# A change to a kernel

A Trainium2 kernel in raw Bass. Each change is traced through the code before it is run; then its result is given, and at the end why.

## The inputs

From the reference program:

~~~python
kernel_name = 'mk_xattn_ffn_d1_seqx_r2_bac3b0'
~~~

The reference program's inputs, by name, type and shape:

~~~text
x: float32 [8, 512, 512]
ctx_1024: float32 [8, 512, 512]
L0_xattn_W_proj: float32 [512, 512]
L0_xattn_b_proj: float32 [512]
L0_ffn_wf: float32 [512, 512]
L0_ffn_uf: float32 [512, 512]
L0_ffn_bf: float32 [512]
L0_ffn_wi: float32 [512, 512]
L0_ffn_ui: float32 [512, 512]
L0_ffn_bi: float32 [512]
L0_ffn_wc: float32 [512, 512]
L0_ffn_uc: float32 [512, 512]
L0_ffn_bc: float32 [512]
L0_ffn_wo: float32 [512, 512]
L0_ffn_uo: float32 [512, 512]
L0_ffn_bo: float32 [512]
L0_ffn_in_c: float32 [512]
~~~

## The kernel

This version passes the check below. Parts that the changes do not touch are left out, as marked.

~~~python
from contextlib import ExitStack
import concourse.bass as bass
from concourse import mybir
F32 = mybir.dt.float32
F32R = mybir.dt.float32r
ALU = mybir.AluOpType
ACT = mybir.ActivationFunctionType
P = 128
HEAD = 32
HPG = P // HEAD
WINDOW = 64
KEYS = P + 2 * WINDOW
EPS = 1e-5
NEG = -3.0e38
DMA = 16
def bass_xattn_ffn(nc, x, x_t, ctx_rows, ctx_t, w_proj, b_proj, w_gates, u_gates, biases, w_out, u_out, b_out, in_c,
                   out, x1_dram, x2_dram, x2t_dram, recip_dram):
    B, T, D = x.shape
    TT = T // P
    G = D // P
    SCALE = float(HEAD) ** -0.5
    NG = 3
    UNITS = NG * G
    TILES = B * TT
    SLOTS = TILES * G
    ALL_UNITS = B * UNITS
    KSTEPS = 2 * G
    KEY0 = [max(P * t - WINDOW, 0) for t in range(TT)]
    SEEN = [min(P * (t + 1) + WINDOW, T) - KEY0[t] for t in range(TT)]
    MASK0 = [WINDOW + KEY0[t] - (P * t - WINDOW) for t in range(TT)]
    MASKW = KEYS + 2 * WINDOW
    HALF_SEES = [[slice(max(P * t + WINDOW * (a - 1), 0) - KEY0[t], min(P * t + WINDOW * (a + 2), T) - KEY0[t])
                  for a in range(2)] for t in range(TT)]
    OWN0 = [P * t - KEY0[t] for t in range(TT)]
    BLK = 32
    SIDES = []
# ... lines 37 to 42 left out
    SIDE_Q = [slice(WINDOW if t == 0 else 0, WINDOW if t == TT - 1 else P) for t in range(TT)]
    FIRST_CELL = G * TT + 3
    OWN_BANKS = FIRST_CELL + 1
    WHOLE = OWN_BANKS // G
    SENT = 2 * TT + 1
    FIRST_TWO = G * SENT
    TURNED_X = SENT + 2
    XR = 4
    PAIR = 2
    MOVED = [j for j in range(SENT - 1, TILES) if j % TT < TT - 1]
    def moved(n):
        return sum(j < n for j in MOVED)
    def moves_landed(n):
        return DMA * (P // BLK) * moved(n)
    def by_tensor(n):
        return n - moved(n)
    chunks = [(gt, u, k) for gt in range(NG) for u in (1, 0) for k in range(0, G, PAIR)]
    NCH = len(chunks)
    cell_order = [(u, k) for u in range(2) for k in range(G)]
    cell_order += [(u, G + k) for u in range(2) for k in range(G)]
    cell_order += [(u, k) for u in range(2, UNITS - 1) for k in range(KSTEPS)]
    cell_order += [(UNITS - 1, G + k) for k in range(G)] + [(UNITS - 1, k) for k in range(G)]
    state_read = max(j for j, (_, part) in enumerate(cell_order) if part >= G)
    orders = [[(u, k) for u in range(UNITS) for k in range(G)]] + [cell_order] * (B - 1)
    first_of = [{u: min(j for j, (v, _) in enumerate(o) if v == u) for u in range(UNITS)} for o in orders]
    last_of = [{u: max(j for j, (v, _) in enumerate(o) if v == u) for u in range(UNITS)} for o in orders]
    products = [(b, j) for b in range(B) for j in range(len(orders[b]))]
    PER_SLOT = [len(o) // (TT * G) for o in orders]
    def v_loads(i):
        if G * i >= OWN_BANKS:
            return 1 + (i % TT > 0) + (i % TT < TT - 1)
        return 2
    steps = []
    cells_done = 0
    gates_due = []
    renewals = []
    late = []
    def cells(n):
        nonlocal cells_done
        for b, j in products[cells_done:cells_done + n]:
            u, _ = orders[b][j]
            steps.append(("cell", (b, j)))
            if j == last_of[b][u]:
                steps.append(("gate", UNITS * b + u))
                gates_due.append((cells_done + products[cells_done:].index((b, j)), ("blend", UNITS * b + u)))
            if b > 0 and j == state_read:
                renewals.extend(("state", G * b + m) for m in range(G - 1))
        cells_done += min(n, len(products) - cells_done)
    def gates(ago=0):
        steps.extend(late)
        late.clear()
        while gates_due and cells_done - gates_due[0][0] > ago:
            _, (kind, unit) = gates_due.pop(0)
            steps.append((kind, unit))
            b, u = unit // UNITS, unit % UNITS
            if u == UNITS - 1 or (b == 0 and u % NG == NG - 1):
                late.append(("state", G * b + u // NG))
    def renew():
        steps.extend(renewals)
        renewals.clear()
    def tile_steps(kind, i):
        if 0 <= i < TILES:
            steps.append((kind, i))
    steps += [("load_x", 0), ("load_k", 0), ("load_x", 1), ("load_v", 0), ("load_x", 2)]
    steps += [("load_k", 1), ("load_v", 1)]
    steps += [("ln1", 0), ("ln1b", 0), ("bias", 0), ("query", 0), ("query_out", 0), ("ln1", 1)]
    steps += [("score", 0), ("score", 1), ("exp", 0), ("recip", 0)]
    SPLIT_AT = {1: [0], 2: [1], G: [2, 3], 2 * G: [4, 5, 6], 3 * G: [7, 8, 9], 4 * G: [10, 11]}
    LOAD_AT = {0: [0, 1, 2], 1: [3], G - 1: [4], G: [5], G + 2: [6], G + 3: [7], 2 * G + 2: [8], 2 * G + 3: [9],
               3 * G: [10], 3 * G + 1: [11]}
    STATE_CHUNKS = [max(c for c in range(NCH) if chunks[c][:2] == (gt, 1)) for gt in range(NG)]
    row_at = {G + 1: 0, 3 * G + 1: 1, 4 * G + 1: 2}
    n = 0
    while cells_done < len(products):
        i, s = n // G, n % G
        if n >= FIRST_TWO:
            both = [m for m in (n, n + 1) if m < SLOTS]
            ahead = [m for m in (n + 2, n + 3) if m < SLOTS]
            steps.extend(("turn", m) for m in both)
            if s == 0:
                tile_steps("ln1", i + 2)
            cells(2)
            if s == 0 and i + 1 < TURNED_X:
                tile_steps("query", i + 1)
            if s == 2 and i - 1 not in MOVED:
                tile_steps("turn2", i - 1)
            gates(2)
            steps.extend(("score", m) for m in ahead[:1])
            if s == 2 and i - 1 not in MOVED:
                tile_steps("turn2_lo", i - 1)
            steps.extend(("score", m) for m in ahead[1:])
            if s == 0:
                tile_steps("load_k", i + 1)
                tile_steps("load_v", i + 1)
                tile_steps("query_out" if i + 1 < TURNED_X else "load_q", i + 1)
            else:
                tile_steps("load_x", i + 3)
            steps.extend(("exp", m) for m in ahead)
            steps.extend(("value", m) for m in both)
            if s == 0:
                tile_steps("proj", i - 1)
            else:
                tile_steps("mult", i)
            gates()
            renew()
            cells(3)
            steps.extend(("recip", m) for m in ahead[:1])
            if s == 0:
                tile_steps("resid", i - 1)
                tile_steps("stat2", i - 1)
            else:
                tile_steps("halves", i)
            steps.extend(("recip", m) for m in ahead[1:])
            if s == 0:
                tile_steps("send", i)
            steps.extend(("sides", m) for m in ahead[:1])
            if s == 0 and i + 1 >= TURNED_X:
                tile_steps("query_norm", i + 1)
            gates()
            cells(7)
            if s == 0:
                tile_steps("ln2b", i - 1)
            else:
                if i - 1 in MOVED:
                    tile_steps("turn2", i - 1)
                    tile_steps("turn2_lo", i - 1)
                if i + 2 < TILES:
                    steps.append(("norm_rows", i))
                tile_steps("bias", i + 2)
            gates(3)
            steps.extend(("sides", m) for m in ahead[1:])
            renew()
            n += 2
            if n == SLOTS + G:
                steps.append(("load_out", 0))
            continue
        steps.extend(("load_w", c) for c in LOAD_AT.get(n, []))
        early = n <= FIRST_CELL
        if s == 1 and early:
            tile_steps("resid", i - 1)
        if n - 1 in row_at:
            steps.append(("column", row_at[n - 1]))
        if n < SLOTS:
            steps.append(("turn", n))
        if s == 1 and early:
            tile_steps("stat2", i - 1)
            steps.extend(("rest", c) for c in SPLIT_AT.get(n - 1, [])[1:2])
        if s == 3 and early:
            tile_steps("ln1", i + 2)
        if early:
            steps.append(("exp", n + 1))
        else:
            cells(2)
            if s > 0:
                tile_steps((None, "query", "turn2", "spread")[s], (None, i + 1, i - 1, i)[s])
        if n + 2 < SLOTS:
            steps.append(("score", n + 2))
        if s == 1:
            tile_steps("ln2b", i - 1)
        if s == 3 and i >= WHOLE:
            tile_steps("mult", i)
        if early:
            tile_steps(("proj", "query", "turn2", "spread")[s], (i - 1, i + 1, i - 1, i)[s])
        elif n + 1 < SLOTS:
            steps.append(("exp", n + 1))
        if s == 1:
            tile_steps("query_out", i + 1)
        if n < SLOTS:
            steps.append(("value", n))
        if n in row_at:
            steps.append(("row", row_at[n]))
        gates()
        if n - 1 in row_at:
            steps.append(("column_sum", row_at[n - 1]))
        if s == 2:
            steps.extend(("rest", c) for c in SPLIT_AT.get(n - 2, [])[2:3])
        if n + 1 < SLOTS:
            steps.append(("recip", n + 1))
            if n + 1 >= OWN_BANKS:
                steps.append(("sides", n + 1))
        if s == 0:
            tile_steps("ln1b", i + 1)
            steps.extend(("rest", c) for c in SPLIT_AT.get(n, [])[0:1])
            tile_steps("bias", i + 1)
            if not early:
                tile_steps("proj", i - 1)
                tile_steps("resid", i - 1)
                tile_steps("stat2", i - 1)
            if i + 2 < SENT:
                tile_steps("load_k", i + 2)
            tile_steps("load_v", i + 1) if i > 0 else None
        if n == FIRST_TWO - 3:
            tile_steps("load_k", SENT)
        if s == 2:
            tile_steps("load_x", i + 3)
            if not early:
                tile_steps("ln1", i + 2)
        if s == 3 and early:
            tile_steps("mult", i)
        if s == 3 and i >= WHOLE:
            tile_steps("halves", i)
        if n == FIRST_TWO - 1:
# ... lines 245 to 255 left out
        if n >= FIRST_CELL:
            cells(PER_SLOT[min((n - FIRST_CELL) // (TT * G), B - 1)] - 2)
        renew()
        n += 1
# ... lines 260 to 264 left out
    RING = 8
# ... lines 266 to 272 left out
    HALF = D // 2
    H_RING = 6
    with ExitStack() as ctx:
        def sb(name, shape, dt):
            return ctx.enter_context(nc.sbuf_tensor(name, shape, dt))
        def pb(name):
            return ctx.enter_context(nc.psum_tensor(name, [P, 512], F32))
        def sem(name):
            return ctx.enter_context(nc.semaphore(name))
        gate_w = sb("gate_w", [P, NG, 2, 2, G, D], F32R)
        state = sb("state", [P, G, T], F32)
        with nc.sbuf_tensor("early_w", [P, 2 * G, D], F32) as early_w:
            raw_w = [early_w[:, k:k + PAIR, :] for k in range(0, 2 * G, PAIR)]
        RAW = len(raw_w)
# ... lines 287 to 316 left out
        MEAN, RSTD = HPG * G, HPG * G + 6
# ... lines 318 to 352 left out
        masked = sem("masked"); inverted = sem("inverted"); inv_turned = sem("inv_turned"); padded = sem("padded"); banks_zero = sem("banks_zero"); turned_b = sem("turned_b"); cleared = sem("cleared")
        attn_t = sem("attn_t"); x1_done = sem("x1_done")
        stat2 = sem("stat2"); aggr2 = sem("aggr2"); var2 = sem("var2"); x2_done = sem("x2_done"); x2_lo = sem("x2_lo"); x2_blocks = sem("x2_blocks")
        in_gate = sem("in_gate"); kept = sem("kept"); cell = sem("cell"); c_lo = sem("c_lo")
        bias_half = sem("bias_half"); c0_zero = sem("c0_zero"); c0_lo = sem("c0_lo")
        column_turned = sem("column_turned"); column_sum = sem("column_sum"); biased = sem("biased")
        out_lo = sem("out_lo"); emptied_ps = sem("emptied_ps"); last_summed = sem("last_summed")
        q_ready = sem("q_ready"); expd = sem("expd"); turned_a = sem("turned_a"); recip_out = sem("recip_out")
        attn_round = sem("attn_round"); wp_hi = sem("wp_hi")
        x2_hi = sem("x2_hi"); w_hi = sem("w_hi"); gated = sem("gated"); c_hi = sem("c_hi")
# ... lines 363 to 388 left out
        score_at = [KEYS * (n % 2) if n >= FIRST_TWO + 2 else 0 for n in range(SLOTS)]
        key_home = [i % 2 if i < SENT else 0 for i in range(TILES)]
        ps_ring = ps_a + [ps_v, ps_m] + ps_g
        block = ctx.enter_context(nc.Block())
        def need(eng, s, n):
            if n > 0:
                eng.wait_ge(s, n)
        @block.sync
        def _(sp):
# ... lines 398 to 402 left out
            def load_x1(first, last):
                for o in range(first, last):
                    b, t = outs[o]
                    sp.dma_start(x1_ring[o % X1_RING], x1_rows[TT * b + t]).then_inc(x1_in[o % X1_RING], DMA)
            for kind, i in steps:
# ... lines 408 to 412 left out
                if kind == "load_k":
                    need(sp, scored, G * (i if i >= SENT else i - 1))
                    sp.dma_start(keys[:, key_home[i], :, 0:SEEN[t]], k_cols[b, :, :, KEY0[t]:KEY0[t] + SEEN[t]])\
                      .then_inc(k_in[key_home[i]], DMA)
                if kind == "load_v":
# ... lines 418 to 420 left out
                    if G * i < OWN_BANKS:
                        sp.dma_start(values[0:SEEN[t] - P, i % 2, 1], ctx_rows[b, own + P:own + SEEN[t], :])\
                          .then_inc(v_in[i % 2], DMA)
                    if G * i >= OWN_BANKS and t > 0:
                        sp.dma_start(values[0:WINDOW, i % 2, 1], ctx_rows[b, own - WINDOW:own, :])\
                          .then_inc(v_in[i % 2], DMA)
                    if G * i >= OWN_BANKS and t < TT - 1:
                        sp.dma_start(values[WINDOW:P, i % 2, 1], ctx_rows[b, own + P:own + P + WINDOW, :])\
                          .then_inc(v_in[i % 2], DMA)
# ... lines 430 to 436 left out
                if kind == "ln2b":
                    sp.wait_ge(x1_done, i + 1)
                    sp.dma_start(x1_rows[i], xr[:, i % XR, :]).then_inc(x1_out[i % XR], DMA)
                    if i in MOVED:
# ... lines 441 to 450 left out
                if kind == "send":
                    sent = i - SENT
                    sp.wait_ge(inv_turned, sent + 1)
                    sp.dma_start(recip_dram[i].rearrange("c (a j) -> a c j", j=HEAD), invsum_t[:, :])\
                      .then_inc(recip_sent, DMA)
                    sp.wait_ge(recip_sent, DMA * (sent + 1))
                    sp.wait_ge(spread, SENT)
                    sp.wait_ge(attn_split, i - WHOLE)
                    rows = recip_dram[i, 0:HPG * G, :].rearrange("(h g) q -> h (g q)", h=HPG)
                    sp.dma_start(recip_row, rows.unsqueeze(1).to_broadcast([HPG, HEAD, D])).then_inc(recip_in, DMA)
                if kind == "norm_rows":
                    sp.wait_ge(recip_sent, DMA * (i - SENT + 1))
                    sp.wait_ge(x2_turned, by_tensor(i))
                    if i - 1 in MOVED:
                        sp.wait_ge(x2_lo, i)
                    sp.wait_ge(q_ready, i + 2)
                    for a, row in enumerate((MEAN + 2 * (i % 2), RSTD + i % 2)):
                        sp.dma_start(norm_rows[:, a, :], recip_dram[i, row, :].partition_broadcast(P))                          .then_inc(norm_in, DMA)
                if kind == "load_q":
                    sp.wait_ge(scored, G * i)
                    sp.dma_start(queries[:, :, :], x_cols[b, :, :, t * P:(t + 1) * P]).then_inc(xt_in, DMA)
                if kind == "turn2" and b < B - 2:
                    sp.wait_ge(x2_lo, i + 1)
                    sp.dma_start(x2t_dram[b, :, :, :, t * P:(t + 1) * P],
                                 x2t[b % 2][:, :, :, t * P:(t + 1) * P].bitcast(F32)).then_inc(x2t_out[b % 2], DMA)
# ... lines 476 to 487 left out
            def reload(b):
                for part in range(2):
                    sp.dma_start(x2t_home[b][:, part].bitcast(F32), x2t_dram[b, :, part]).then_inc(x2t_in[b], DMA)
# ... lines 491 to 501 left out
            for o in range(len(outs)):
                if o >= 1:
                    b, t = outs[o - 1]
                    sp.wait_ge(summed, o)
                    sp.dma_start(out_rows[TT * b + t], h_ring[(o - 1) % H_RING]).then_inc(stored[(o - 1) % H_RING], DMA)
                    load_x1(o - 1 + X1_RING, min(o + X1_RING, len(outs)))
                if o == 2 * TT + 1:
                    sp.wait_ge(out_sum, 3 * TT)
# ... lines 510 to 519 left out
                sp.wait_ge(stored[r], DMA * (len(range(r, len(outs), H_RING)) + (r == last % H_RING)))
        @block.gpsimd
        def _(pool):
            pool.memset(ident[:, :], 0.0).then_inc(consts, 1)
            pool.memset(mask[:, :], 0.0).then_inc(consts, 1)
            pool.memset(half[:, :], -0.5).then_inc(consts, 1)
            pool.wait_ge(consts, 3)
            pool.affine_select(out=ident[:, :], in_=ident[:, :], compare_op=ALU.not_equal, fill=1.0,
                               base=0, pattern=[[-1, P]], channel_multiplier=1).then_inc(consts, 1)
            pool.affine_select(out=mask[:, :], in_=mask[:, :], compare_op=ALU.is_ge, fill=NEG,
                               base=-WINDOW, pattern=[[1, MASKW]], channel_multiplier=-1).then_inc(consts, 1)
            pool.wait_ge(consts, 5)
            pool.affine_select(out=mask[:, :], in_=mask[:, :], compare_op=ALU.is_ge, fill=NEG,
                               base=3 * WINDOW, pattern=[[-1, MASKW]], channel_multiplier=1).then_inc(consts, 1)
            for kind, i in steps:
                if kind == "ln1":
                    pool.wait_ge(var1, i + 1)
                    pool.tensor_tensor(rs1[:, i % 2:i % 2 + 1], ve1[:, i % 2:i % 2 + 1], half[:, :], ALU.pow)\
                        .then_inc(rstd1, 1)
                if kind == "bias":
                    if i < TURNED_X:
                        pool.wait_ge(ln1, i + 1)
                    else:
                        pool.wait_ge(stat1, i + 1)
                    if i == 0:
                        pool.wait_ge(bp_in, DMA)
                    pool.tensor_tensor(xr[:, i % XR, :], xr[:, i % XR, :], bp_row[:, :], ALU.add).then_inc(xr_ready, 1)
                if kind == "rest":
                    gt, u, k0 = chunks[i]
                    for k in range(k0, k0 + PAIR):
                        pool.wait_ge(w_hi, PAIR * i + k - k0 + 1)
                        pool.tensor_tensor(gate_w[:, gt, u, 1, k, :], raw_w[i % RAW][:, k - k0, :],
                                           gate_w[:, gt, u, 0, k, :].bitcast(F32), ALU.subtract).then_inc(w_lo, 1)
                if kind == "split_proj":
                    for k in range(i, i + PAIR):
                        pool.wait_ge(wp_hi, k + 1)
                        pool.tensor_tensor(proj_w[:, 1, k, :], wp[:, k, :], proj_w[:, 0, k, :].bitcast(F32),
                                           ALU.subtract).then_inc(wp_lo, 1)
                if kind == "halves":
                    pool.wait_ge(attn_round, i - WHOLE + 1)
                    need(pool, projected, i)
                    pool.tensor_tensor(attn_lo[:, :, :], attn if i < SENT else recip[:, :, :], attn_hi[:, :, :].bitcast(F32), ALU.subtract)\
                        .then_inc(attn_split, 1)
                if kind == "recip" and i < G * SENT:
                    pool.wait_ge(inverted, i + 1)
                    need(pool, spread, i // G)
                    pool.tensor_copy(recip[:, i % G, :].rearrange("p (h d) -> p h d", h=HPG),
                                     inv_rows[:, :, i % G].unsqueeze(2).to_broadcast([P, HPG, HEAD]))\
                        .then_inc(inv, 1)
                if kind == "stat2":
                    pool.wait_ge(var2, i + 1)
                    pool.tensor_tensor(rs2[:, i % 2:i % 2 + 1], ve2[:, i % 2:i % 2 + 1], half[:, :], ALU.pow)\
                        .then_inc(rstd2, 1)
            for o in range(len(outs) - 1):
                pool.wait_ge(tanhed, o + 1)
                pool.wait_ge(x1_in[o % X1_RING], DMA * (o // X1_RING + 1))
                row = h_ring[o % H_RING]
                pool.tensor_tensor(row, row, x1_ring[o % X1_RING], ALU.add).then_inc(summed, 1)
        @block.tensor
        def _(pe):
            def product(ps, lhs, rhs, start, stop):
                pe.matmul(ps, lhs[0], rhs[0], start=start, stop=False)
                pe.matmul(ps, lhs[0], rhs[1], start=False, stop=False)
                return pe.matmul(ps, lhs[1], rhs[0], start=False, stop=stop)
            pe.wait_ge(consts, 4)
            for kind, i in steps:
                if kind == "query":
                    pe.wait_ge(ln1, i + 1)
                    need(pe, q_ready, i)
                    if i > SENT:
                        pe.wait_ge(x2_lo, i - 2)
                        pe.wait_ge(recip_out, SENT)
                    else:
                        need(pe, x1_done, i - 1)
                    for g in range(G):
                        mm = pe.transpose(ps_m[:, g * P:(g + 1) * P], xn[:, g * P:(g + 1) * P], ident[:, :])
                    mm.then_inc(q_turned, 1)
                if kind == "score":
                    tile, g = i // G, i % G
                    if g == 0:
                        pe.wait_ge(k_in[key_home[tile]], DMA * key_home[:tile + 1].count(key_home[tile]))
                        pe.wait_ge(q_ready, tile + 1)
                    if i >= FIRST_TWO + 2:
                        pe.wait_ge(masked, HPG * (i - i % 2))
                        pe.wait_ge(turned_a, i - i % 2)
                    else:
                        need(pe, masked, HPG * i)
                        if i - 2 >= OWN_BANKS:
                            pe.wait_ge(turned_a, i - 1)
                    if i == 0:
                        pe.wait_ge(banks_zero, HPG)
                    for a in range(2):
                        q, k = slice(WINDOW * a, WINDOW * (a + 1)), HALF_SEES[tile % TT][a]
                        for h in range(HPG):
                            rows = slice(HEAD * h, HEAD * (h + 1))
                            mm = pe.matmul(ps_a[h][q, score_at[i] + k.start:score_at[i] + k.stop], queries[rows, g, q],
                                           keys[rows, key_home[tile], g, k], start=True, stop=True)
                    mm.then_inc(scored, 1)
                if kind == "turn":
                    own = OWN0[i // G % TT]
                    if i < OWN_BANKS:
                        need(pe, turned_a, i)
                        need(pe, turned_b, i)
                        for c in range(2):
                            some = min(SEEN[i // G % TT] - c * P, P)
                            for h in range(HPG):
                                pe.wait_ge(expd, HPG * i + h + 1)
                                mm = pe.transpose(ps_g[c][0:some, h * P:(h + 1) * P],
                                                  probs[:, i % 2, h, c * P:c * P + some], ident[:, :])
                            mm.then_inc((turned, turned_2)[c], 1)
                        continue
                    if i >= FIRST_TWO:
                        pe.wait_ge(masked, HPG * (i - i % 2 + 2))
                    else:
                        pe.wait_ge(masked, HPG * (i + 1) + 1)
                    for h in range(HPG):
                        pe.wait_ge(expd, HPG * i + h + 1)
                        mm = pe.transpose(ps_turn[i][:, h * P:(h + 1) * P], probs[:, i % 2, h, own:own + P], ident[:, :])
                    mm.then_inc(turned, 1)
                if kind == "value":
                    tile, g = i // G, i % G
                    pe.wait_ge(turned_a, i + 1)
                    pe.wait_ge(turned_b, i + 1)
                    if g == 0:
                        pe.wait_ge(v_in[tile % 2], DMA * sum(v_loads(j) for j in range(tile % 2, tile + 1, 2)))
                        need(pe, attn_t, tile)
                    if i < OWN_BANKS:
                        for c in range(2):
                            some = min(SEEN[tile % TT] - c * P, P)
                            for h in range(HPG):
                                d = slice(g * P + HEAD * h, g * P + HEAD * (h + 1))
                                mm = pe.matmul(ps_v[HEAD * h:HEAD * (h + 1), g * P:(g + 1) * P],
                                               values[0:some, tile % 2, c, d], probs_t[0:some, HPG * c + h, :],
                                               start=(c == 0), stop=(c == 1))
                        mm.then_inc(valued, 1)
                        continue
                    for h in range(HPG):
                        d = slice(g * P + HEAD * h, g * P + HEAD * (h + 1))
                        pe.matmul(ps_v[HEAD * h:HEAD * (h + 1), g * P:(g + 1) * P], values[:, tile % 2, 0, d],
                                  own_home[i][:, h, :], start=True, stop=False)
                    side = SIDE_Q[tile % TT]
                    for h in range(HPG):
                        d = slice(g * P + HEAD * h, g * P + HEAD * (h + 1))
                        mm = pe.matmul(ps_v[HEAD * h:HEAD * (h + 1), g * P + side.start:g * P + side.stop],
                                       values[:, tile % 2, 1, d], side_home[i][:, h, side],
                                       start=False, stop=True)
                    mm.then_inc(valued, 1)
                if kind == "row":
                    pe.wait_ge(c0_lo, 1)
                    pe.wait_ge(w_lo, PAIR * (STATE_CHUNKS[i] + 1))
                    pe.wait_ge(q_ready, min(n for n in row_at if row_at[n] == i) // G + 2)
                    for k in range(G):
                        for part in range(2):
                            mm = pe.matmul(ps_m[0:HEAD, :], c0_cols[:, k, :], gate_w[:, i, 1, part, k, :],
                                           start=(k == 0 and part == 0), stop=(k == G - 1 and part == 1))
                    mm.then_inc(row_done, 1)
                if kind == "spread":
                    pe.wait_ge(inv, G * (i + 1))
                    need(pe, q_ready, min(i + 2, TILES))
                    need(pe, x2_lo, i)
                    for g in range(G):
                        mm = pe.transpose(ps_m[:, g * P:(g + 1) * P], recip[:, g, :], ident[:, :])
                    mm.then_inc(spread, 1)
                if kind == "proj":
                    need(pe, x2_lo, i)
                    if i == 0:
                        pe.wait_ge(wp_in, DMA)
                    if i < WHOLE:
                        pe.wait_ge(attn_t, i + 1)
                        for k in range(G):
                            mm = pe.matmul(ps_m[:, :], attn[:, k, :], wp[:, k, :], start=(k == 0), stop=(k == G - 1))
                    else:
                        pe.wait_ge(wp_lo, G)
                        pe.wait_ge(attn_split, i - WHOLE + 1)
                        if i + 1 >= SENT:
                            pe.wait_ge(q_ready, min(i + 3, TURNED_X))
                            pe.wait_ge(x2_lo, i)
                        for k in range(G):
                            mm = product(ps_m[:, :], (attn_hi[:, k, :], attn_lo[:, k, :]),
                                         (proj_w[:, 0, k, :], proj_w[:, 1, k, :]), k == 0, k == G - 1)
                    mm.then_inc(projected, 1)
                if kind == "turn2" and i not in MOVED:
                    pe.wait_ge(x2_done, i + 1)
                    need(pe, q_ready, min(i + 3, TURNED_X))
                    need(pe, column_turned, len([n for n in row_at if n < G * (i + 1) + 2]))
                    for k in range(G):
                        mm = pe.transpose(ps_m[:, k * P:(k + 1) * P], x2[:, k * P:(k + 1) * P], ident[:, :])
                    mm.then_inc(x2_turned, 1)
                if kind == "cell":
                    b, j = i
                    u, part = orders[b][j]
                    m, gt, k = u // NG, u % NG, part % G
                    if j == 0:
                        pe.wait_ge(w_lo, PAIR * NCH)
                        pe.wait_ge(turned_a, OWN_BANKS)
                        pe.wait_ge(turned_b, OWN_BANKS)
                        pe.wait_ge(x2_lo, TT * (b + 1))
                    if j == first_of[b][u]:
                        need(pe, gated, UNITS * b + u - 1)
                    if u == 0 and part >= G:
                        pe.wait_ge(c_lo, G * (b - 1) + k + 1)
                    if part < G:
                        moving = (x2t[b % 2][:, 0, k, :], x2t[b % 2][:, 1, k, :])
                    else:
                        moving = (state_hi[:, k, :], state_lo[:, k, :])
                    w = gate_w[:, gt, part // G, :, k, m * P:(m + 1) * P]
                    mm = product(ps_g[u % 2][:, :], (w[:, 0, :], w[:, 1, :]), moving, j == first_of[b][u], j == last_of[b][u])
                    if j == last_of[b][u]:
                        mm.then_inc(gate_sum, 1)
                    if b > 0 and j == state_read:
                        mm.then_inc(state_used, 1)
            for j, (b, t) in enumerate(items):
                ps = ps_ring[j % RING]
                if j == 0:
                    pe.wait_ge(out_lo, G)
                if j == 2:
                    pe.wait_ge(out_lo, 2 * G)
                    pe.wait_ge(c_lo, G * B)
                if j == RING - 2:
                    pe.wait_ge(gated, ALL_UNITS)
                if j >= RING:
                    pe.wait_ge(emptied_ps, empty_at[j - RING] + 1)
                if b != "base" and b < B - 2:
                    pe.wait_ge(x2t_in[b], 2 * DMA)
                cols = slice(t * P, (t + 1) * P)
                if j == len(items) - 1:
                    for c in range(2):
                        n = slice(HALF * c, HALF * (c + 1))
                        if c > 0:
                            pe.wait_ge(emptied_ps, empty_at[j + c - RING] + 1)
                        for k in range(G):
                            mm = product(ps_ring[(j + c) % RING][:, n], (x2t_home[b][:, 0, k, cols], x2t_home[b][:, 1, k, cols]),
                                         (wo_hi[:, k, n], wo_lo[:, k, n]), k == 0, k == G - 1)
                        mm.then_inc(out_sum, 1)
                    continue
                for k in range(G):
                    if b == "base":
                        mm = product(ps[:, :], (state_hi[:, k, cols], state_lo[:, k, cols]),
                                     (uo_hi[:, k, :], uo_lo[:, k, :]), k == 0, k == G - 1)
                    else:
                        mm = product(ps[:, :], (x2t_home[b][:, 0, k, cols], x2t_home[b][:, 1, k, cols]),
                                     (wo_hi[:, k, :], wo_lo[:, k, :]), k == 0, k == G - 1)
                mm.then_inc(out_sum, 1)
        @block.scalar
        def _(act):
            act.dma_start(c0[:, :], in_c).then_inc(c_in, DMA)
# ... lines 766 to 768 left out
            for kind, i in steps:
                if kind == "query_out":
                    act.wait_ge(q_turned, i + 1)
                    need(act, scored, G * i)
                    act.activation(queries[:, :, :], ps_m[:, :].rearrange("p (g q) -> p g q", g=G), ACT.Copy)\
                       .then_inc(q_ready, 1)
                if kind == "halve_c0":
                    act.wait_ge(c_in, DMA)
# ... lines 777 to 790 left out
                if kind == "spread":
                    act.wait_ge(spread, i + 1)
                    act.activation(attn, ps_m[:, :].rearrange("p (g q) -> p g q", g=G), ACT.Copy).then_inc(recip_out, 1)
                if kind == "halves":
                    act.wait_ge(attn_t, i + 1)
                    need(act, projected, i)
                    act.activation(attn_hi[:, :, :], attn if i < SENT else recip[:, :, :], ACT.Copy).then_inc(attn_round, 1)
                if kind == "split_proj":
                    if i == 0:
# ... lines 800 to 802 left out
                if kind == "turn2":
# ... lines 804 to 809 left out
                    act.wait_ge(x2_turned, by_tensor(i + 1))
                    if t == 0 and b >= 2:
                        act.wait_ge(gate_sum, UNITS * (b - 1))
                        act.wait_ge(x2t_out[b % 2], DMA * TT * (b // 2))
# ... lines 814 to 821 left out
                if kind == "gate":
# ... lines 823 to 828 left out
                    else:
                        need(act, cell, G * b + m)
                    act.activation(gate[:, min(gt, 1), :], ps_g[i % 2][:, :], ACT.Tanh,
                                   bias=(first_bias if b == 0 else bias)[:, gt, m:m + 1],
                                   scale=1.0 if gt == 0 else 0.5).then_inc(gated, 1)
# ... lines 834 to 853 left out
        def _(dve):
# ... lines 855 to 858 left out
            for kind, i in steps:
# ... lines 860 to 868 left out
                if kind == "ln1b":
                    r = i % 2
                    dve.wait_ge(rstd1, i + 1)
                    need(dve, q_turned, i)
                    if i > SENT:
                        dve.wait_ge(x2_turned, by_tensor(i - 2))
                    if i - 2 < WHOLE:
                        need(dve, projected, i - 1)
                    elif i <= SENT + 1:
                        dve.wait_ge(attn_split, i - 1 - WHOLE)
                    dve.tensor_scalar(xn[:, :], xr[:, i % XR, :], mv1[:, r, 0:1], rs1[:, r:r + 1],
                                      ALU.subtract, ALU.mult).then_inc(ln1, 1)
                if kind == "query_norm":
                    mean, rstd = [norm_rows[:, a, :].unsqueeze(1).to_broadcast([P, G, P]) for a in range(2)]
                    dve.wait_ge(xt_in, DMA * (i - TURNED_X + 1))
                    dve.wait_ge(norm_in, 2 * DMA * (i - TURNED_X + 1))
                    dve.tensor_tensor(queries[:, :, :], queries[:, :, :], mean, ALU.subtract).then_inc(centred, 1)
                    dve.wait_ge(centred, i - TURNED_X + 1)
                    dve.tensor_tensor(queries[:, :, :], queries[:, :, :], rstd, ALU.mult).then_inc(q_ready, 1)
                if kind == "score":
                    t = i // G % TT
# ... lines 890 to 893 left out
                    for h in range(HPG):
                        dve.tensor_tensor_reduce(probs[:, i % 2, h, 0:SEEN[t]],
                                                 ps_a[h][:, score_at[i]:score_at[i] + SEEN[t]],
                                                 mask[:, MASK0[t]:MASK0[t] + SEEN[t]], -SCALE, -NEG, ALU.add, ALU.min,
                                                 rowmin[:, i % 2, h:h + 1]).then_inc(masked, 1)
                if kind == "recip":
                    r, g = i // G % 2, i % G
                    dve.wait_ge(expd, HPG * (i + 1))
                    if i == 0:
                        dve.wait_ge(padded, 1)
                    need(dve, inv, min(i - G + 1, G * SENT))
                    need(dve, inv_turned, i // G - SENT)
                    dve.reciprocal(inv_rows[:, :, g], rowsum[:, r, g, :]).then_inc(inverted, 1)
                if kind == "send":
                    dve.wait_ge(inverted, G * (i + 1))
                    need(dve, recip_sent, DMA * (i - SENT))
                    dve.wait_ge(rstd1, min(i + 3, TILES))
                    dve.transpose(invsum_t[:, :], invsum[:, :]).then_inc(inv_turned, 1)
                if kind == "turn" and i < OWN_BANKS:
                    some = min(SEEN[i // G % TT] - P, P)
                    dve.wait_ge(turned_2, i + 1)
                    need(dve, valued, i)
# ... lines 916 to 931 left out
                if kind == "mult":
                    dve.wait_ge(valued, G * (i + 1))
                    if i < SENT:
                        dve.wait_ge(recip_out, i + 1)
                        dve.tensor_tensor(tile_row[:, :], ps_v[:, :], tile_row[:, :], ALU.mult).then_inc(attn_t, 1)
                    else:
                        dve.wait_ge(recip_in, DMA * (i - SENT + 1))
                        dve.tensor_tensor(recip_row, ps_v[:, :], recip_row, ALU.mult).then_inc(attn_t, 1)
                if kind == "resid":
                    row = xr[:, i % XR, :]
                    dve.wait_ge(projected, i + 1)
                    dve.wait_ge(xr_ready, i + 1)
                    dve.tensor_tensor(row, ps_m[:, :], row, ALU.add).then_inc(x1_done, 1)
                if kind == "stat2":
                    r = i % 2
                    row = xr[:, i % XR, :]
                    dve.wait_ge(x1_done, i + 1)
                    dve.bn_stats(st2[:, r, :], row).then_inc(stat2, 1)
                    dve.wait_ge(stat2, i + 1)
# ... lines 951 to 954 left out
                if kind == "ln2b":
                    r = i % 2
                    dve.wait_ge(rstd2, i + 1)
                    dve.wait_ge(q_turned, min(i + 3, TURNED_X))
                    need(dve, x2_turned, by_tensor(i))
                    if i + 2 >= TURNED_X:
                        dve.wait_ge(q_ready, min(i + 3, TILES))
                    dve.tensor_scalar(x2[:, :], xr[:, i % XR, :], mv2[:, r, 0:1], rs2[:, r:r + 1],
                                      ALU.subtract, ALU.mult).then_inc(x2_done, 1)
                if kind == "turn2" and i in MOVED:
                    b, t = i // TT, i % TT
                    dve.wait_ge(x2_moved, moves_landed(i + 1))
                    dve.transpose(x2[:, :].rearrange("p (k q) -> p k q", k=G),
                                  x2t[b % 2][:, 1, :, t * P:(t + 1) * P].bitcast(F32)).then_inc(x2_blocks, 1)
                if kind == ("turn2_lo" if isinstance(i, int) and i + 1 >= SENT else "turn2"):
                    b, t = i // TT, i % TT
                    cols = slice(t * P, (t + 1) * P)
                    dve.wait_ge(x2_hi, i + 1)
                    if i in MOVED:
                        dve.tensor_tensor(x2t[b % 2][:, 1, :, cols], x2[:, :].rearrange("p (k q) -> p k q", k=G),
                                          x2t[b % 2][:, 0, :, cols].bitcast(F32), ALU.subtract).then_inc(x2_lo, 1)
                        continue
                    dve.tensor_tensor(x2t[b % 2][:, 1, :, cols], ps_m[:, :].rearrange("p (k q) -> p k q", k=G),
                                      x2t[b % 2][:, 0, :, cols].bitcast(F32), ALU.subtract).then_inc(x2_lo, 1)
                if kind == "halve_c0":
                    dve.memset(c0_cols[:, :, :].bitcast(F32), 0.0).then_inc(c0_zero, 1)
# ... lines 981 to 1002 left out
                if kind == "blend":
                    b, m, gt = i // UNITS, i % UNITS // NG, i % NG
                    if gt == 1:
                        dve.wait_ge(gated, i + 1)
                        dve.scalar_tensor_tensor(out=gate[:, 0, :], in0=gate[:, 1, :], scalar=1.0, in1=gate[:, 0, :],
                                                 op0=ALU.add, op1=ALU.mult).then_inc(in_gate, 1)
                    if gt == 2 and b == 0:
                        dve.wait_ge(c_in, DMA)
                        dve.wait_ge(gated, i + 1)
# ... lines 1012 to 1017 left out
                        dve.tensor_tensor(state[:, m, :], gate[:, 1, :], gate[:, 0, :], ALU.add).then_inc(cell, 1)
                    if gt == 2 and b > 0:
                        dve.wait_ge(gated, i + 1)
                        dve.scalar_tensor_tensor(out=gate[:, 1, :], in0=gate[:, 1, :], scalar=1.0, in1=state[:, m, :],
# ... lines 1022 to 1065 left out
def kernel(x, ctx_1024, L0_xattn_W_proj, L0_xattn_b_proj, L0_ffn_wf, L0_ffn_uf, L0_ffn_bf, L0_ffn_wi,
# ... lines 1067 to 1070 left out
    def transposed(a):
        return np.ascontiguousarray(np.swapaxes(np.asarray(a), -1, -2))
    def columns(a):
        return np.ascontiguousarray(np.asarray(a).reshape(-1, P).T)
# ... lines 1075 to 1085 left out
    d = {n: nc.dram_tensor(n, a.shape, mybir.dt.from_np(a.dtype), kind="ExternalInput").ap()
         for n, a in arrays.items()}
    out = nc.dram_tensor("out", arrays["x"].shape, F32, kind="ExternalOutput").ap()
    x1_dram = nc.dram_tensor("x1_dram", arrays["x"].shape, F32, kind="Internal").ap()
    B, T, D = arrays["x"].shape
    x2_dram = nc.dram_tensor("x2_dram", (B * T // P, P, D), F32, kind="Internal").ap()
    recip_dram = nc.dram_tensor("recip_dram", (B * T // P, HEAD, P), F32, kind="Internal").ap()
    x2t_dram = nc.dram_tensor("x2t_dram", (B, P, 2, D // P, T), F32, kind="Internal").ap()
# ... lines 1094 to 1100 left out
~~~

## The check

Each version is built for the chip and then run in the instruction-level simulator with its race detector on. The run must end, and the outputs must be finite and agree with the reference within bounds. A version can fail by a data race, a semaphore race, a deadlock, NaN or inf, wrong values, a read of memory that it has not written, or a refusal by the build. The simulator fills memory that was never written with NaN and refuses most reads of bytes that still belong to an earlier tile. The race detector takes semaphore waits and drains, with what follows from them, as order. Queue order serves between TensorE's matmuls and transposes, except in the row-tile case below; on another engine it does not order a compute instruction's write after an earlier compute instruction's read, whatever the distance. It also counts as data races, when nothing orders them, two engines on one PSUM bank and 32-partition quadrant, reads included; two matmuls from different row tiles of one tiling mode into one bank and quadrant; and two Pool instructions in which different Q7 cores both read or both write the same 16 partitions, the cores being counted from each operand's start partition. A wait on an engine's compute instruction covers its earlier compute instructions. Most reads of SBUF or PSUM bytes last written under another tensor's name are refused, padding included.

## Change 1, to the kernel above

~~~diff
--- before.py
+++ after.py
@@ -122,8 +122,6 @@
             if s == 0:
                 tile_steps("ln1", i + 2)
             cells(2)
-            if s == 0 and i + 1 < TURNED_X:
-                tile_steps("query", i + 1)
             if s == 2 and i - 1 not in MOVED:
                 tile_steps("turn2", i - 1)
             gates(2)
@@ -134,7 +132,8 @@
             if s == 0:
                 tile_steps("load_k", i + 1)
                 tile_steps("load_v", i + 1)
-                tile_steps("query_out" if i + 1 < TURNED_X else "load_q", i + 1)
+                if i + 1 >= TURNED_X:
+                    tile_steps("load_q", i + 1)
             else:
                 tile_steps("load_x", i + 3)
             steps.extend(("exp", m) for m in ahead)
@@ -158,6 +157,9 @@
             steps.extend(("sides", m) for m in ahead[:1])
             if s == 0 and i + 1 >= TURNED_X:
                 tile_steps("query_norm", i + 1)
+            if s == 0 and i + 1 < TURNED_X:
+                tile_steps("query", i + 1)
+                tile_steps("query_out", i + 1)
             gates()
             cells(7)
             if s == 0:
@@ -587,8 +589,7 @@
                     pe.wait_ge(ln1, i + 1)
                     need(pe, q_ready, i)
                     if i > SENT:
-                        pe.wait_ge(x2_lo, i - 2)
-                        pe.wait_ge(recip_out, SENT)
+                        pe.wait_ge(x1_done, i - 1)
                     else:
                         need(pe, x1_done, i - 1)
                     for g in range(G):
@@ -692,7 +693,7 @@
                         pe.wait_ge(wp_lo, G)
                         pe.wait_ge(attn_split, i - WHOLE + 1)
                         if i + 1 >= SENT:
-                            pe.wait_ge(q_ready, min(i + 3, TURNED_X))
+                            pe.wait_ge(q_ready, min(i + 2, TURNED_X))
                             pe.wait_ge(x2_lo, i)
                         for k in range(G):
                             mm = product(ps_m[:, :], (attn_hi[:, k, :], attn_lo[:, k, :]),
~~~

### Trace

1. Hunks in order.
- Hunk 1: in the `n >= FIRST_TWO` branch, `("query", i + 1)` no longer follows `cells(2)`.
- Hunk 2: `query_out` leaves the slot after `load_v`; `load_q` stays there for `i + 1 >= TURNED_X`.
- Hunk 3: `query` and `query_out` return after `send`, `sides`, before `gates(); cells(7)`. These touch xn, ps_m, queries, q_turned, q_ready.
- Hunk 4: PE query with `i > SENT` waits `x1_done, i - 1` instead of `x2_lo, i - 2` and `recip_out, SENT`.
- Hunk 5: proj with `i + 1 >= SENT` waits q_ready `min(i + 2, TURNED_X)` instead of `i + 3`.

2. Which trips change? The ps_m row has 512 columns, G*P wide, so G=4; a cell moves T columns into one 512-column bank and TT=4 fits. Then SENT=9, TURNED_X=11, FIRST_TWO=36, FIRST_CELL=19, OWN_BANKS=20, WHOLE=5, and MOVED starts 8, 9, 10, 12. In the paired branch i starts at 9. `i + 1 < 11` holds only at n=36, so only query 10 moves. Query 9 (n=33) takes the else arm.

3. New order at n=36: turn 36/37, ln1 11, cells, score 38, score 39, load_k/load_v 10, exp, value 36/37, proj 8, cells, recip 38, resid 8, stat2 8, recip 39, send 9, sides, query 10, query_out 10, cells(7), ln2b 8. The ps_m order was query 10 then proj 8; it is now proj 8 then query 10.

4. Does proj 8 overwrite ps_m before its earlier readers finish? They are query_out 9, the turn2 7 readers, and the ACT copy of spread 8.
- `q_ready >= min(10, 11) = 10` covers query_out 9.
- `x2_lo >= 8` covers turn2 7: its DVE subtraction reads ps_m after waiting `x2_hi, i + 1`.
- Spread 8 has no direct wait in proj. The chain is attn_split >= 4, Pool halves 8 after attn_round 4, ACT halves 8 after attn_t 9, DVE mult 8 after `recip_out, i + 1` = 9. That increment is on the ACT copy out of ps_m, so the removed recip_out wait is implied.

5. Does query 10 overwrite proj 8's result? `pe.wait_ge(x1_done, i - 1)` is 9, the increment on resid 8, whose tensor_tensor reads ps_m. The dropped `x2_lo >= 8` was already taken by proj 8 earlier on the same PE stream. `need(pe, q_ready, 10)` remains. PE transposes after PE products into one bank need only queue order here; both use the full 128 rows, so no differing row tiles. The bank is free when query 10 writes.

6. Who writes ps_m after query 10? Tiles 8, 9 and 10 are MOVED, so their turn2 uses no PE, and the last spread is 8. Next is proj 9 at n=40, waiting q_ready min(11, 11)=11, which is query_out 10's copy. Proj 10 and turn2 11 also ask for 11. These readers are ordered.

7. Does xn survive the longer wait? The waits of ln1b and ln2b suggest that xn, x2 and attn share bytes; the allocations are left out. ln1b 10 waits attn_split 4, so halves 8 has finished with attn. Its own position is in lines left out (245 to 255, perhaps), but the old query 10 needed it before an earlier point, so delay cannot hurt. The next likely writer, ln2b 8, waits `q_turned, min(i + 3, TURNED_X)` = 11. norm_rows 9 waits q_ready 11, and no spread 9 exists. xn holds.

8. queries: query_out 10 waits scored 40, met by scores 0 to 39, all earlier. Score 40 (n=38) waits q_ready 11, so it reads the new data. load_q 11 waits scored 44, after the old data is read.

9. Can q_ready reach 11 through another incrementer? DVE's query_norm 11 also increments it, but it waits xt_in from load_q 11, which waits scored 44, which needs q_ready 11 from ACT. No semaphore ambiguity follows.

10. Deadlock: is any wait on a later step? Query 10 needs ln1 11, q_ready 10 and resid 8, all earlier. ACT's query_out 10 needs query 10 and score 39. proj 8 would have hung at q_ready 11, but hunk 5 asks 10. Between the old and new slots, resid 8 needs projected 9 and xr_ready 9; send 9 needs inverted 40 (recip 39, earlier) and rstd1 12 (ln1 11). Printed waits on q_turned 11 or q_ready 11 sit at ln2b 8, norm_rows 9, score 40 and proj 9, all later. The cells before query 10 wait on gates already issued earlier on ACT. No cycle appears.

11. Indirect users of proj 8's old q_ready 11: resid 8 writes xr[0], while ln1b 10 reads xr[2]. halves 9 rewrites attn_hi/attn_lo after projected 9, independent of query 10. Nothing printed leaned on the lost edge; the left-out ln1, sides and load_x waits cannot be read.

12. Weighing: no fault found. The riskiest new access is query 10 writing ps_m after proj 8, closed by `pe.wait_ge(x1_done, i - 1)`; next is proj 8 over spread 8's result, closed through attn_split. The forecast is a pass, with the left-out lines as residual risk.

Verdict before the run: it passes the check (chance of passing: 87 in 100).

### Result

The version passed the check. It also gave the right result on a Trainium2 chip.

## Why change 1 passed

A near version deadlocked:

~~~text
DeadlockException: Deadlock detected!
simulate(): machine quiescent with 6 timeline(s) still parked — deadlock:
  Core 0: PE waits for ACT, ACT waits for PE.
  Core 0: PE is stuck at I-3358 (EventSemaphore, just before kernel.py:583): q_ready (Sem204) is 10 and must be >= 11. ACT I-9769 (Activation, kernel.py:774) would add 1, but comes 1 instruction after I-9768, where ACT is stuck; 21 more instructions would add to it.
  Core 0: ACT is stuck at I-9768 (EventSemaphore, just before kernel.py:774): q_turned (Sem217) is 10 and must be >= 11. PE I-3387 (Matmult, kernel.py:596) would add 1, but comes 26 instructions after I-3358, where PE is stuck.
[cut]
~~~

From that version to this one:

~~~diff
--- before.py
+++ after.py
@@ -694,5 +694,5 @@
                         pe.wait_ge(attn_split, i - WHOLE + 1)
                         if i + 1 >= SENT:
-                            pe.wait_ge(q_ready, min(i + 3, TURNED_X))
+                            pe.wait_ge(q_ready, min(i + 2, TURNED_X))
                             pe.wait_ge(x2_lo, i)
                         for k in range(G):
~~~

At `n = 36` (`i = 9`) the new order puts `proj 8` ahead of `query 10`. PE takes its steps in order, so `proj 8` must not wait for anything `query 10` leads to. Inside `proj 8` the step's own `i` is 8, so `min(i + 2, TURNED_X)` is 10, the count that `query_out 9` leaves.

The near version differs only there: `min(i + 3, TURNED_X)` gives 11. Its message shows PE parked at I-3358 with `q_ready` 10, needing 11. The ACT instruction that would add 1 is held by `q_turned` 10, needing 11, and the PE matmul that would raise that one (I-3387) comes after I-3358. That is the cycle. The rule is in the code and the message: a wait may not need an increment that depends on a later step of its own engine.

The lower count loses no order on `ps_m`. `proj 8` comes after `query_out 9` by `q_ready` 10, after `turn2 7` by `pe.wait_ge(x2_lo, i)` at 8, and after the copy of `spread 8` through `attn_split` 4, whose chain passes DVE's `dve.wait_ge(recip_out, i + 1)` at 9. `query 10` overwrites the product only after `pe.wait_ge(x1_done, i - 1)` at 9, which `resid 8` raises after reading `ps_m`. The chip's right result was observed, not inferred from the simulator.

The trace in hindsight. Step 10 decided it: "proj 8 would have hung at q_ready 11, but hunk 5 asks 10", which is what the near version's message shows. Steps 4 and 5 close the `ps_m` hazard: `x2_lo` 8, `attn_split` 4 and `x1_done` 9 recount correctly. TT = 4 and G = 4 in step 2 are inferred from the widths; the message's 10 and 11 agree with them. Step 7 guessed that `xn`, `x2` and `attn` share bytes and could not see where `ln1b 10` is placed; step 11 left unseen `ln1`, `sides` and `load_x` waits open. The pass settles that these broke nothing in this run, though it does not show which unseen lines hold them.

To carry over. When a step is moved behind another on the same engine, recount each semaphore threshold of the step now in front: it must not include what the moved step leads to, and the moved step needs a wait that covers the last reader of the bank they share.
